# Row-tiled matmuls for one low-rank correction term in the second-pass product-6 groups, with their semaphores

A Trainium2 kernel in raw Bass, reviewed for correctness before it was run.

## The reference

~~~python
import numpy as np
import jax
import jax.numpy as jnp
def _softmax(x, axis=-1):
    return jax.nn.softmax(x, axis=axis)
def _gelu(x):
    return jax.nn.gelu(x, approximate=True)
def _silu(x):
    return jax.nn.silu(x)
def _sigmoid(x):
    return jax.nn.sigmoid(x)
def _layernorm(x, axis=-1, eps=1e-05):
    m = jnp.mean(x, axis=axis, keepdims=True)
    v = jnp.var(x, axis=axis, keepdims=True)
    return (x - m) / jnp.sqrt(v + eps)
def _scatter_add(tgt, idx, src, axis=0):
    return tgt.at[idx].add(src)
def _segment_sum(src, seg, n):
    return jax.ops.segment_sum(src, seg, n)
kernel_name = 'mk_adaln_ffn_d1_seqx_r2_4e7306'
def setup_inputs(seed: int=0):
    np.random.seed(seed)
    _w = jnp.asarray
    def _rec_inputs():
        import jax
        import jax.numpy as jnp
        _rk = jax.random.key(seed)
        x = -8.015e-05 + 0.9999 * jax.random.normal(jax.random.fold_in(_rk, 1), (16, 512, 1024), jnp.float32)
        _lenS = 512 - jax.random.randint(jax.random.fold_in(_rk, 7), (16,), 0, max(1, 512 // 4) + 1, jnp.int32)
        _lenS2 = 512 - jax.random.randint(jax.random.fold_in(_rk, 8), (16,), 0, max(1, 512 // 4) + 1, jnp.int32)
        cond_1024 = 0.00191187 + 0.999416 * jax.random.normal(jax.random.fold_in(_rk, 11), (16, 512), jnp.float32)
        return (x, cond_1024)
    x, cond_1024 = _rec_inputs()
    def _L0_cond_setup():
        import jax, jax.numpy as jnp
        import numpy as np
        B, N, V_DIM, Q_DIM = (128, 100, 1024, 512)
        key = jax.random.key(seed)
        k1, k2, k3, k4 = jax.random.split(key, 4)
        v = jax.random.normal(k1, (B, N, V_DIM), dtype=jnp.float32)
        q = jax.random.normal(k2, (B, Q_DIM), dtype=jnp.float32)
        W3 = jax.random.normal(k3, (Q_DIM, V_DIM), dtype=jnp.float32) * (1.0 / np.sqrt(Q_DIM))
        b3 = jnp.zeros((V_DIM,), dtype=jnp.float32)
        W2 = jax.random.normal(k4, (V_DIM, V_DIM), dtype=jnp.float32) * (1.0 / np.sqrt(V_DIM))
        b2 = jnp.zeros((V_DIM,), dtype=jnp.float32)
        return {'v': v, 'q': q, 'W3': W3, 'b3': b3, 'W2': W2, 'b2': b2}
    _L0_cond_all = _L0_cond_setup()
    _L0_cond_in = {k: v for k, v in _L0_cond_all.items() if k in ('W3', 'b3', 'W2', 'b2')}
    del _L0_cond_all
    def _L0_ffn_setup():
        import jax, jax.numpy as jnp
        import numpy as np
        B, S, D, E, R, TOP_K = (4, 2048, 1024, 6, 16, 2)
        key = jax.random.key(seed)
        ks = jax.random.split(key, 9)
        scale = 0.02
        return {'x': jax.random.normal(ks[0], (B, S, D), dtype=jnp.float32), 'W_base': jax.random.normal(ks[1], (D, D), dtype=jnp.float32) * scale, 'b_base': jax.random.normal(ks[2], (D,), dtype=jnp.float32) * scale, 'A_s': jax.random.normal(ks[3], (D, R), dtype=jnp.float32) * scale, 'B_s': jax.random.normal(ks[4], (R, D), dtype=jnp.float32) * scale, 'A_r': jax.random.normal(ks[5], (E, D, R), dtype=jnp.float32) * scale, 'B_r': jax.random.normal(ks[6], (E, R, D), dtype=jnp.float32) * scale, 'W_router': jax.random.normal(ks[7], (D, E), dtype=jnp.float32) * scale, 'b_router': jax.random.normal(ks[8], (E,), dtype=jnp.float32) * scale}
    _L0_ffn_all = _L0_ffn_setup()
    _L0_ffn_in = {k: v for k, v in _L0_ffn_all.items() if k in ('W_base', 'b_base', 'A_s', 'B_s', 'A_r', 'B_r', 'W_router', 'b_router')}
    del _L0_ffn_all
    return {'x': x, 'cond_1024': cond_1024, 'L0_cond_W3': _L0_cond_in['W3'], 'L0_cond_b3': _L0_cond_in['b3'], 'L0_cond_W2': _L0_cond_in['W2'], 'L0_cond_b2': _L0_cond_in['b2'], 'L0_ffn_W_base': _L0_ffn_in['W_base'], 'L0_ffn_b_base': _L0_ffn_in['b_base'], 'L0_ffn_A_s': _L0_ffn_in['A_s'], 'L0_ffn_B_s': _L0_ffn_in['B_s'], 'L0_ffn_A_r': _L0_ffn_in['A_r'], 'L0_ffn_B_r': _L0_ffn_in['B_r'], 'L0_ffn_W_router': _L0_ffn_in['W_router'], 'L0_ffn_b_router': _L0_ffn_in['b_router']}
def reference(x, cond_1024, L0_cond_W3, L0_cond_b3, L0_cond_W2, L0_cond_b2, L0_ffn_W_base, L0_ffn_b_base, L0_ffn_A_s, L0_ffn_B_s, L0_ffn_A_r, L0_ffn_B_r, L0_ffn_W_router, L0_ffn_b_router):
    import jax
    import jax.numpy as jnp
    def _L0_cond_ref(v, q, W3, b3, W2, b2):
        import jax, jax.numpy as jnp
        import numpy as np
        B, N, V_DIM, Q_DIM = (128, 100, 1024, 512)
        q_emb = jax.nn.relu(q @ W3 + b3)
        n = v.shape[1]
        v_sum = jnp.sum(v, axis=1, keepdims=True)
        x = (n * v + v_sum) * q_emb[:, None, :]
        return jax.nn.relu(x @ W2 + b2)
    def _L0_ffn_ref(x, W_base, b_base, A_s, B_s, A_r, B_r, W_router, b_router):
        import jax, jax.numpy as jnp
        import numpy as np
        B, S, D, E, R, TOP_K = (4, 2048, 1024, 6, 16, 2)
        base_out = jax.lax.stop_gradient(jnp.einsum('bsd,df->bsf', x, W_base) + b_base)
        shared_out = jnp.einsum('bsr,rf->bsf', jnp.einsum('bsd,dr->bsr', x, A_s), B_s)
        gates = jax.nn.softmax(jnp.einsum('bsd,de->bse', x, W_router) + b_router, axis=-1)
        topk_w, topk_i = jax.lax.top_k(gates, TOP_K)
        w_per_e = jnp.sum(topk_w[..., None] * jax.nn.one_hot(topk_i, E, dtype=x.dtype), axis=2)
        h = jnp.einsum('bsd,edr->bser', x, A_r)
        hw = h * w_per_e[..., None]
        routed_out = jnp.einsum('bser,erf->bsf', hw, B_r)
        return base_out + shared_out + routed_out
    x = x + _L0_ffn_ref(_L0_cond_ref(x, cond_1024, L0_cond_W3, L0_cond_b3, L0_cond_W2, L0_cond_b2), L0_ffn_W_base, L0_ffn_b_base, L0_ffn_A_s, L0_ffn_B_s, L0_ffn_A_r, L0_ffn_B_r, L0_ffn_W_router, L0_ffn_b_router)
    return x
_drawn_inputs = setup_inputs
def setup_inputs(seed=0):
    import zlib
    import numpy as np
    out = dict(_drawn_inputs(seed))
    spreads = {'L0_cond_b3': (0.0, 0.1), 'L0_cond_b2': (0.0, 2.0)}
    factors = {'L0_ffn_b_base': 200.0, 'L0_ffn_b_router': 200.0}
    for name, (base, spread) in spreads.items():
        noise = np.random.default_rng([zlib.crc32(name.encode()), seed]).standard_normal(out[name].shape)
        drawn = base * np.exp(spread * noise) if base else spread * noise
        out[name] = jnp.asarray(drawn.astype(out[name].dtype))
    for name, factor in factors.items():
        out[name] = (out[name] * factor).astype(out[name].dtype)
    return out
~~~

## The kernel before

This version passed the check below.

Parts that the change does not touch are left out, as marked.

~~~python
from contextlib import ExitStack
import concourse.bass as bass
from concourse import mybir
F32 = mybir.dt.float32
F32R = mybir.dt.float32r
ALU = mybir.AluOpType
ACT = mybir.ActivationFunctionType
AX = mybir.AxisListType
P = 128
NPROD = 7
H = 4
G11, G22, G12, G21 = range(4)
ONTO = (2, 3, 4, 6)
BATCH_OF = {G11: 0, G21: 0, G12: 1, G22: 1}
HALF_OF = {G11: 0, G21: 1, G12: 0, G22: 1}
C11, C12, C22, C21 = range(4)
GB, GA = range(2)
Q11, Q12, Q21, Q22 = range(4)
def adaln_ffn(nc, xT, condT, w3, w2, b2, wbase, bbase, acat, bcat, brouter, outT, E, R):
    NB, K, _, T = xT.shape
    NP = NB // 2
    D = K * P
    QK = w3.shape[1]
    AC = P
    assert E + (E + 1) * R <= AC
    TT = T // P
    HALF = K // 2
    OPS = NPROD * H
    LAST = NP - 1
    ALL = 2 * NP
    y_dram = nc.dram_tensor("y_scratch", (NB, K, P, T), F32, kind="Internal").ap()
    hw_dram = nc.dram_tensor("hw_scratch", (NB, AC, T), F32, kind="Internal").ap()
    logits_dram = nc.dram_tensor("logits_scratch", (NB, E, T), F32, kind="Internal").ap()
    gates_dram = nc.dram_tensor("gates_scratch", (NB, E, T), F32, kind="Internal").ap()
    with ExitStack() as ctx:
        def sb(name, shape, dt=F32, stack=ctx):
            return stack.enter_context(nc.sbuf_tensor(name, shape, dt))
        def sem(name):
            return ctx.enter_context(nc.semaphore(name))
# ... lines 40 to 114 left out
        stage2.close()
        low_hi = sb("low_hi", [AC, D], F32R)
        low_lo = sb("low_lo", [AC, D], F32R)
        ha_hi = sb("ha_hi", [AC, T], F32R)
        ha_lo = sb("ha_lo", [AC, T], F32R)
        hb_lo = sb("hb_lo", [AC, T], F32R)
        hb_hi = sb("hb_hi", [AC, T], F32R)
        hd = sb("hd", [AC, T])
        ps = ctx.enter_context(nc.psum_tensor("ps", [P, 8, T], F32))
        Z_BANK = 4
        H_BANK = {GA: 6, GB: 7}
        Q_BANK, QT_BANK, WARM_BANK = 4, 6, 0
        q_tok = [ps[:, QT_BANK + h, 0:HALF * NB].rearrange("p (m b) -> p m b", b=NB) for h in range(2)]
        warm_set = sem("warm_set")
        cond_loaded = sem("cond_loaded")
# ... lines 130 to 153 left out
        first_mean = sem("first_mean")
        first_x1 = sem("first_x1")
        x_scaled = {q: sem(f"x_scaled{q}") for q in (G11, G22, G21)}
        shift_made = [sem(f"shift_made{q}") for q in ("a1", "b2", "t1", "a2")]
        shift2_made = sem("shift2_made")
        t1_made = sem("t1_made")
        t2_made = sem("t2_made")
        t3_made = sem("t3_made")
        t4_made = sem("t4_made")
        hi_done = sem("hi_done")
        lo_done = sem("lo_done")
        op_used = sem("op_used")
        bank_done = sem("bank_done")
        p0_copied = sem("p0_copied")
        u2_copied = sem("u2_copied")
        u4_copied = sem("u4_copied")
        c11_done = sem("c11_done")
        relu_done = sem("relu_done")
        c12_done = sem("c12_done")
        c22_done = sem("c22_done")
        c21_done = sem("c21_done")
        buf1_stored = [sem(f"buf1_stored{j}") for j in range(H)]
        buf2_stored = [sem(f"buf2_stored{j}") for j in range(H)]
        buf3_stored = [sem(f"buf3_stored{j}") for j in range(H)]
        a_loaded = sem("a_loaded")
        a_hi_made = sem("a_hi_made")
        a_made = sem("a_made")
        yhi_done = sem("yhi_done")
        ylo_done = sem("ylo_done")
        y_used = sem("y_used")
        h_copied = sem("h_copied")
        logits_stored = sem("logits_stored")
        logits_loaded = sem("logits_loaded")
        gate_step = sem("gate_step")
        shift_ready = sem("shift_ready")
        exp_done = sem("exp_done")
        gates_ready = sem("gates_ready")
        gates_stored = sem("gates_stored")
        grow_loaded = sem("grow_loaded")
        hw_ready = sem("hw_ready")
        hw_stored = [sem("hwb_stored"), sem("hwa_stored")]
        wl_loaded = [sem(f"wl_loaded{n}") for n in range(NPROD)]
        wh_loaded = [sem(f"wh_loaded{n}") for n in range(NPROD)]
        wb_s1 = sem("wb_s1")
        wb_s2 = sem("wb_s2")
        wb_s4 = sem("wb_s4")
        wb_s3 = sem("wb_s3")
        wb_hi_done = sem("wb_hi_done")
        wb_lo_done = sem("wb_lo_done")
        low_loaded = sem("low_loaded")
        low_hi_done = sem("low_hi_done")
        low_done = sem("low_done")
        ha_loaded = sem("ha_loaded")
        hb_loaded = sem("hb_loaded")
        hd_loaded = sem("hd_loaded")
        hd_made = sem("hd_made")
        lr_hi_done = sem("lr_hi_done")
        lr_lo_done = sem("lr_lo_done")
        lr_done = sem("lr_done")
        c11_low = sem("c11_low")
        c11_out = sem("c11_out")
        x12_loaded = [sem(f"x12_loaded{j}") for j in range(H)]
        x22_added = sem("x22_added")
        x21_added = sem("x21_added")
        last_half_stored = sem("last_half_stored")
        def slot(g, n, k):
            return H * ((g + n) % 2) + k
        def op_no(g, n, k):
            return OPS * g + H * n + k + 1
        def used_no(g, n, k):
            return (H - 1) * (NPROD * g + n) + k + 1
        def group_no(g, n, j):
            return OPS * g + H * n + j + 1
        def four(g, j):
            return H * g + j + 1
        def scaled_no(i, q, k):
            return H * (i - (q == G11)) + k + 1
        def y_no(i, c, j):
            return 4 * H * i + H * c + j + 1
        def gate_no(i, w):
            return 2 * i + w + 1
        def loads(g, q, n=0):
            if g < NP:
                return 16 * (g + 1)
            return 16 * (NP + {G11: 1, G21: 1, G12: 3, G22: 2}[q] * (g - NP) + n + 1)
        tile = lambda q, k: H * q + k
        STEPS = 10
        WB_ORDER = (0, 1, 3, 2, 4, 5, 6)
        wb_no = lambda n, k: H * WB_ORDER.index(n) + k + 1
        block = ctx.enter_context(nc.Block())
        @block.sync
        def _(sp):
            def load_x(i, q, k):
                sp.dma_start(src[:, tile(q, k), :], xT[2 * i + BATCH_OF[q], H * HALF_OF[q] + k]
                             ).then_inc(x_loaded[tile(q, k)], 16)
            def load_y(p, q, k):
                if q == G11:
                    sp.wait_ge(buf1_stored[k], 16 * (2 * p + 1))
                elif q == G12:
                    sp.wait_ge(buf1_stored[k], 16 * (2 * p + 2))
                elif q == G22:
                    sp.wait_ge(buf3_stored[k], 16 * (p + 1))
                else:
                    sp.wait_ge(buf2_stored[k], 16 * (p + 1))
                sp.dma_start(src[:, tile(q, k), :], y_dram[2 * p + BATCH_OF[q], H * HALF_OF[q] + k]
                             ).then_inc(x_loaded[tile(q, k)], 16)
            def load_next(i, q, k):
                if i < LAST:
                    load_x(i + 1, q, k)
                else:
                    load_y(0, q, k)
            def load_w3(h, k):
                sp.dma_start(w3_raw[:, h, k], w3[h, k]).then_inc(w3_loaded[h * QK + k], 16)
            def load_w2(q, raw, k):
                sp.dma_start(raw[:, k, :], w2[q // 2, H * (q % 2) + k]).then_inc(w2_loaded[H * min(q, Q21) + k], 16)
            def load_quadrant(out, q, done):
                first = K * (q // 2) + H * (q % 2)
                sp.dma_start(out, wbase[first:first + H].rearrange("k p w -> p k w")).then_inc(done, 16)
            def store_logits(i, w):
                sp.wait_ge(h_copied, gate_no(i, w))
                sp.dma_start(logits_dram[2 * i + (w == GB)], h_sb[w][0:E, :]).then_inc(logits_stored, 16)
# ... lines 275 to 323 left out
            def pair(i):
# ... lines 325 to 328 left out
                if last:
                    sp.wait_ge(bank_done, group_no(i, 0, H - 1))
                    load_quadrant(wl_raw[:, 0], Q11, wl_loaded[0])
                for j in range(H if i > 0 else 2):
# ... lines 333 to 347 left out
                if last:
                    sp.wait_ge(bank_done, group_no(i, 2, H - 1))
                    load_quadrant(wl_raw[:, 2], Q21, wl_loaded[2])
                    load_quadrant(wh_raw[:, 2], Q22, wh_loaded[2])
# ... lines 352 to 360 left out
                for k in range(H):
                    sp.wait_ge(lo_done, op_no(i, 5, k))
                    load_next(i, G11, k)
                    if k == 0 and i > 0:
                        load_grow(i - 1, GA)
                    if k > 0:
# ... lines 367 to 374 left out
                for k in range(H):
                    sp.wait_ge(lo_done, op_no(i, 6, k))
                    load_next(i, G21, k)
                    if k == 0 and i > 0:
                        store_hw(i - 1, GA)
                    if k > 0:
# ... lines 381 to 388 left out
                if last:
                    sp.wait_ge(bank_done, group_no(i, 5, H - 1))
                    load_quadrant(wl_raw[:, 5], Q11, wl_loaded[5])
                    load_quadrant(wh_raw[:, 5], Q21, wh_loaded[5])
# ... lines 393 to 397 left out
            def load_ha(p):
                if p == 0:
                    sp.wait_ge(y_used, y_no(LAST, C21, H - 1))
                else:
                    sp.wait_ge(bank_done, group_no(NP + p - 1, 6, H - 1))
                sp.wait_ge(hw_stored[GA], 16 * (p + 1))
                sp.dma_start(ha_raw[:], hw_dram[2 * p]).then_inc(ha_loaded, 16)
            def load_hb(p):
                if p > 0:
                    sp.wait_ge(bank_done, group_no(NP + p - 1, 5, H - 1))
                    sp.wait_ge(hw_stored[GB], 16 * (p + 1))
                else:
                    sp.wait_ge(hw_stored[GB], 16 * NP)
                sp.dma_start(hb_raw[:], hw_dram[2 * p + 1]).then_inc(hb_loaded, 16)
            def load_hd(p):
                if p > 0:
                    sp.wait_ge(lr_lo_done, 3 * p)
                else:
                    sp.wait_ge(c21_done, four(LAST, H - 1))
                sp.dma_start(hd[:], hw_dram[2 * p]).then_inc(hd_loaded, 16)
            def pair2(p):
# ... lines 419 to 434 left out
                for k in range(H):
                    sp.wait_ge(lo_done, op_no(g, 3, k))
                    sp.dma_start(src[:, tile(G12, k), :], xT[2 * p, k]).then_inc(x_loaded[tile(G12, k)], 16)
                    if k == 1 and p == 0:
                        store_gates(LAST, GB)
                if p == 0:
# ... lines 441 to 492 left out
        def _(pool):
# ... lines 494 to 503 left out
            def shift_of(i, q, ks=range(H)):
                for k in ks:
                    if q == G12:
                        pool.wait_ge(t1_made, four(i, k))
                    else:
                        pool.wait_ge(x_scaled[q], scaled_no(i, q, k))
                at = slice(H * q + ks[0], H * q + ks[0] + len(ks))
                nc.gpsimd.tensor_scalar(shift[:, at], vsum[:, at], 1.0 / T, None,
                                        ALU.mult).then_inc(shift_made[q], len(ks))
            def shift2_of(i, ks=range(H)):
# ... lines 514 to 538 left out
        def _(act):
# ... lines 540 to 547 left out
            def free(g, n, k):
                if k < H - 1:
                    act.wait_ge(op_used, used_no(g, n, k) - 2 * (H - 1))
                else:
                    act.wait_ge(bank_done, group_no(g, n, H - 1) - 2 * H)
            def high(g, n, k, first=False):
                func, source, shifted = ACT.Copy, src, False
                if n == 2:
                    source, t = buf3, k
# ... lines 557 to 565 left out
                elif g < NP:
                    act.wait_ge(shift_made[q], four(g - (n == 0), k))
                    shifted = True
                elif n == 3:
                    act.wait_ge(t1_made, four(g, k))
                else:
                    act.wait_ge(x_loaded[t], loads(g, q))
                    func = ACT.Copy if n == 0 else ACT.Relu
                if not first:
                    free(g, n, k)
                if shifted:
# ... lines 577 to 598 left out
            def copy_p0(g, j):
                act.wait_ge(bank_done, group_no(g, 0, j))
                if g > 0:
                    act.wait_ge(buf1_stored[j], 16 * 2 * g)
                if 0 < g <= NP:
                    act.wait_ge(y_used, y_no(g - 1, C12, j))
                nc.scalar.activation(buf1[:, j, :], ps[:, j, :], ACT.Copy).then_inc(p0_copied, 1)
            def copy_u2(g, j):
                act.wait_ge(bank_done, group_no(g, 2, j))
                if g > 0:
                    act.wait_ge(buf2_stored[j], 16 * g)
                if 0 < g <= NP:
                    act.wait_ge(y_used, y_no(g - 1, C21, j))
                nc.scalar.activation(buf2[:, j, :], ps[:, j, :], ACT.Copy).then_inc(u2_copied, 1)
            def copy_u4(g, j):
                act.wait_ge(bank_done, group_no(g, 3, j))
                if g == 0:
                    nc.scalar.activation(src[:, tile(G12, j), :], ps[:, j, :], ACT.Copy).then_inc(u4_copied, 1)
                    return
                act.wait_ge(t4_made, four(g, j))
                act.wait_ge(t3_made, four(g, j))
                act.wait_ge(lo_done, op_no(g, 2, j))
                nc.scalar.activation(buf3[:, j, :], ps[:, j, :], ACT.Copy).then_inc(u4_copied, 1)
            def relu(i, j):
                act.wait_ge(c11_done, four(i, j))
                nc.scalar.activation(buf1[:, j, :], buf1[:, j, :], ACT.Relu).then_inc(relu_done, 1)
            def c12(i, j):
                act.wait_ge(bank_done, group_no(i, 4, j))
                act.wait_ge(buf1_stored[j], 16 * (2 * i + 1))
                act.wait_ge(y_used, y_no(i, C11, j))
                nc.scalar.activation(buf1[:, j, :], ps[:, j, :], ACT.Relu, bias=b2_sb[:, j:j + 1]
                                     ).then_inc(c12_done, 1)
            def copy_h(i, w):
                act.wait_ge(y_used, y_no(i, C22 if w == GB else C21, H - 1))
                if i > 0:
                    act.wait_ge(hw_stored[w], 16 * i)
                nc.scalar.activation(h_sb[w][:], ps[0:AC, H_BANK[w], :], ACT.Copy).then_inc(h_copied, 1)
            def exponent(i, w):
                act.wait_ge(shift_ready, gate_no(i, w))
# ... lines 638 to 662 left out
            act.wait_ge(q_sum, 2)
            nc.scalar.activation(qrow[:, D // 2:D], ps[0:NB, Q_BANK + 1, :], ACT.Copy).then_inc(q_copied, 1)
            first_total(2)
            first_hi(1)
# ... lines 667 to 672 left out
            for k in range(1, H):
                x_scale(0, G21, k)
                high(0, 1, k - 1, True)
            high(0, 1, H - 1, True)
            for k in range(H):
                x_scale(0, G22, k)
# ... lines 679 to 693 left out
            def wb_high(n, k):
                if n == 3:
                    act.wait_ge(bank_done, group_no(LAST, 3, H - 1))
                    act.wait_ge(wb_s1, k + 1)
                elif n == 2:
# ... lines 699 to 710 left out
            def pair(i):
# ... lines 712 to 773 left out
                else:
# ... lines 775 to 801 left out
                    for j in range(H):
# ... lines 803 to 805 left out
                        if j in (1, 2):
                            y_high(i, C11, j + 1)
                        if not last:
                            x_scale(i + 1, G22, j)
                    y_high(i, C12, 0)
                    c12(i, H - 1)
                    y_high(i, C12, 1)
                    for j in range(H):
                        high(i, 6, j)
                        if j >= 2:
                            y_high(i, C12, j)
                        if not last:
                            x_scale(i + 1, G11, j)
                        else:
                            wb_high(3, j)
                    y_high(i, C22, 0)
                    for j in range(H):
                        high(i + 1, 0, j)
                        if j > 0:
                            y_high(i, C22, j)
                        if not last:
                            x_scale(i + 1, G21, j)
                        else:
# ... lines 829 to 831 left out
            def lr_high_a(p):
                act.wait_ge(ha_loaded, 16 * (p + 1))
                if p > 0:
                    act.wait_ge(bank_done, group_no(NP + p - 1, 6, H - 1))
                nc.scalar.activation(ha_hi[:], ha_raw[:], ACT.Copy).then_inc(lr_hi_done, 1)
            def lr_high_b(p):
                act.wait_ge(hb_loaded, 16 * (p + 1))
                if p > 0:
                    act.wait_ge(bank_done, group_no(NP + p - 1, 5, H - 1))
                else:
                    act.wait_ge(gates_ready, 2 * NP)
                nc.scalar.activation(hb_hi[:], hb_raw[:], ACT.Copy).then_inc(lr_hi_done, 1)
            def lr_high_d(p):
                act.wait_ge(hd_made, p + 1)
                act.wait_ge(lr_done, four(p, H - 1))
                nc.scalar.activation(ha_hi[:], hd[:], ACT.Copy).then_inc(lr_hi_done, 1)
            def pair2(p):
                g = NP + p
                if p == 0:
                    y_high(LAST, C21, 0)
                for j in range(H):
                    high(g, 1, j)
                    if p == 0 and j == 0:
                        copy_h(LAST, GB)
                    elif p == 0:
# ... lines 857 to 866 left out
                if p == 0:
                    exponent(LAST, GB)
                    act.wait_ge(low_loaded, 16)
                    nc.scalar.activation(low_hi[:], low_raw[:], ACT.Copy).then_inc(low_hi_done, 1)
                lr_high_a(p)
                for j in range(H):
# ... lines 873 to 878 left out
                for j in range(H):
                    high(g, 4, j)
                    if j > 0:
                        copy_u4(g, j - 1)
                    if j == 2 and p > 0:
                        lr_high_b(p)
                if p == 0:
# ... lines 886 to 905 left out
        def _(dve):
            def condition(h):
# ... lines 908 to 913 left out
                nc.vector.tensor_scalar(scaled, part, 0.0, float(T), ALU.max, ALU.mult).then_inc(q_biased, 1)
                nc.vector.tensor_scalar(part, part, 0.0, None, ALU.max).then_inc(q_ready, 1)
            def first_w2_low(k):
                dve.wait_ge(first_hi_done, k + 1)
# ... lines 918 to 933 left out
            def low(g, n, k):
# ... lines 935 to 940 left out
                dve.wait_ge(hi_done, op_no(g, n, k))
                if g < NP and n in (0, 1, 3, 4):
                    nc.vector.scalar_tensor_tensor(act_lo[:, s, :], source, shift[:, t:t + 1],
                                                   act_hi[:, s, :].bitcast(F32), ALU.add,
                                                   ALU.subtract).then_inc(lo_done, 1)
                elif g >= NP and n in (1, 4):
                    nc.vector.scalar_tensor_tensor(act_lo[:, s, :], source, 0.0, act_hi[:, s, :].bitcast(F32),
                                                   ALU.max, ALU.subtract).then_inc(lo_done, 1)
# ... lines 949 to 989 left out
            def t4(g, k):
# ... lines 991 to 995 left out
                else:
                    nc.vector.scalar_tensor_tensor(src[:, tile(G21, k), :], src[:, tile(G21, k), :], 0.0,
                                                   buf3[:, k, :], ALU.max, ALU.subtract).then_inc(t4_made, 1)
            def add_bank(bank, bias, buf, done):
                nc.vector.scalar_tensor_tensor(buf, ps[:, bank, :], bias, buf, ALU.add, ALU.add).then_inc(done, 1)
            def c11(g, j):
                dve.wait_ge(p0_copied, four(g, j))
                dve.wait_ge(bank_done, group_no(g, 1, j))
                bias = b2_sb if g < NP else bb_sb
                add_bank(Z_BANK + (j % 2 if g > 0 else j), bias[:, j:j + 1], buf1[:, j, :], c11_done)
            def c22(g, j):
                dve.wait_ge(u4_copied, four(g, j))
                dve.wait_ge(bank_done, group_no(g, 5, j))
                bias = b2_sb if g < NP else bb_sb
                if g == 0:
                    dve.wait_ge(t4_made, j + 1)
                    nc.vector.scalar_tensor_tensor(buf3[:, j, :], ps[:, j, :], bias[:, H + j:H + j + 1],
                                                   src[:, tile(G12, j), :], ALU.add, ALU.add).then_inc(c22_done, 1)
                else:
                    add_bank(j, bias[:, H + j:H + j + 1], buf3[:, j, :], c22_done)
            def c21(g, j):
                dve.wait_ge(u2_copied, four(g, j))
                dve.wait_ge(bank_done, group_no(g, 6, j))
                bias = b2_sb if g < NP else bb_sb
                add_bank(j, bias[:, H + j:H + j + 1], buf2[:, j, :], c21_done)
            def y_low(i, c, j):
# ... lines 1022 to 1030 left out
                y = {C11: buf1, C12: buf1, C22: buf3, C21: buf2}[c][:, j, :]
                lo = {C11: buf1_lo, C12: buf1_lo, C22: buf3_lo, C21: buf2_lo}[c][:, j, :]
                hi = yhi[:, (y_no(i, c, j) - 1) % 2, :].bitcast(F32)
                if c in (C11, C12):
                    nc.vector.tensor_tensor(lo, y, hi, ALU.subtract).then_inc(ylo_done, 1)
                else:
                    nc.vector.scalar_tensor_tensor(lo, y, 0.0, hi, ALU.max,
                                                   ALU.subtract).then_inc(ylo_done, 1)
            over_experts = [P, TT, E]
# ... lines 1040 to 1084 left out
            dve.wait_ge(q_sum, 1)
            nc.vector.tensor_copy(qrow[:, 0:D // 2], ps[0:NB, Q_BANK, :]).then_inc(q_copied, 1)
            dve.wait_ge(cond_loaded, 16)
            condition(0)
            def first_scale(k):
# ... lines 1090 to 1092 left out
                dve.wait_ge(first_sum, k + 1)
                nc.vector.tensor_scalar(src[:, t, :], src[:, t, :], qn[:, k, 0:1], None,
                                        ALU.mult).then_inc(first_x1, 1)
                nc.vector.tensor_tensor(shift[:, t:t + 1], vsum[:, t:t + 1], q1[:, k, 0:1],
# ... lines 1097 to 1200 left out
            def pair(i):
# ... lines 1202 to 1275 left out
                else:
                    for j in range(H):
                        low(i + 1, 0, j)
                        if j > 0 and i == LAST:
                            y_low(i, C22, j)
                            c21(i, j - 1)
# ... lines 1282 to 1284 left out
                        t1(i + 1, j)
                        if i == LAST and j < H - 1:
                            wb_sum_2(j + 1)
                if i == LAST:
# ... lines 1289 to 1292 left out
            def lr_low_a(p):
                dve.wait_ge(lr_hi_done, 3 * p + 1)
                nc.vector.tensor_tensor(ha_lo[:], ha_raw[:], ha_hi[:].bitcast(F32),
                                        ALU.subtract).then_inc(lr_lo_done, 1)
            def lr_low_b(p):
                dve.wait_ge(hb_loaded, 16 * (p + 1))
# ... lines 1299 to 1302 left out
                nc.vector.tensor_tensor(hb_lo[:], hb_raw[:], hb_hi[:].bitcast(F32),
                                        ALU.subtract).then_inc(lr_lo_done, 1)
            def lr_low_d(p):
                dve.wait_ge(lr_hi_done, 3 * p + 3)
                nc.vector.tensor_tensor(ha_lo[:], hd[:], ha_hi[:].bitcast(F32), ALU.subtract).then_inc(lr_lo_done, 1)
            def c11_add_low(p, j):
                dve.wait_ge(c11_done, four(NP + p, j))
                dve.wait_ge(lr_done, four(p, j))
                nc.vector.tensor_tensor(buf1[:, j, :], ps[:, Z_BANK + j % 2, :], buf1[:, j, :],
                                        ALU.add).then_inc(c11_low, 1)
            def c11_add_x(p, j):
# ... lines 1314 to 1317 left out
            def c12_out(p, j):
                dve.wait_ge(bank_done, group_no(NP + p, 4, j))
                dve.wait_ge(x12_loaded[j], 16 * (p + 1))
                add_bank(j, bb_sb[:, j:j + 1], buf1[:, j, :], c12_done)
# ... lines 1322 to 1331 left out
            def pair2(p):
# ... lines 1333 to 1336 left out
                for j in range(H):
                    low(g, 1, j)
                    if p == 0 and j > 0:
                        y_low(LAST, C21, j)
                    t2(g, j)
                for j in range(H):
                    low(g, 2, j)
                    if p == 0 and j == 0:
                        gate_logits(LAST, GB)
                    if j == H - 1:
                        if p == 0:
                            dve.wait_ge(low_hi_done, 1)
                            nc.vector.tensor_tensor(low_lo[:], low_raw[:], low_hi[:].bitcast(F32),
                                                    ALU.subtract).then_inc(low_done, 1)
                            lr_low_a(p)
# ... lines 1352 to 1358 left out
                for j in range(H):
# ... lines 1360 to 1362 left out
                    if j > 0:
                        c11_add_low(p, j - 1)
                    if j == 0 and p == 0:
                        gate_weights(LAST, GB)
                    elif j == 2 and p == 0:
                        gate_logits(LAST, GA)
                c11_add_low(p, H - 1)
# ... lines 1370 to 1417 left out
            for p in range(NP):
                pair2(p)
            dve.wait_ge(bank_done, group_no(ALL - 1, 6, H - 1))
            for h in range(2):
                part = slice(h * T // 2, (h + 1) * T // 2)
                nc.vector.scalar_tensor_tensor(buf2[:, H - 1, part], ps[:, H - 1, part], bb_sb[:, K - 1:K],
                                               buf2[:, H - 1, part], ALU.add, ALU.add).then_inc(c21_done, 1)
        @block.tensor
        def _(pe):
            def three(out, wh, wl, a_h, a_l, start, stop, onto=False):
                nc.tensor.matmul(out, wh, a_h, start=start, stop=False, skip_group_check=onto)
                nc.tensor.matmul(out, wh, a_l, start=False, stop=False, skip_group_check=onto)
                return nc.tensor.matmul(out, wl, a_h, start=False, stop=stop, skip_group_check=onto)
            def project(h, ks):
                for k in ks:
                    pe.wait_ge(w3_loaded[h * QK + k], 16)
                    mm = nc.tensor.matmul(ps[0:NB, Q_BANK + h, :], cond_sb[:, k, :], w3_raw[:, h, k, :],
                                          start=(k == 0), stop=(k == QK - 1))
                if k == QK - 1:
                    mm.then_inc(q_sum, 1)
            def turn(h):
                pe.wait_ge(q_copied, h + 1)
                for m in range(HALF):
                    cols = slice((h * HALF + m) * P, (h * HALF + m + 1) * P)
                    tr = nc.tensor.transpose(q_tok[h][:, m, :], qrow[:, cols], ident[0:NB, 0:NB])
                tr.then_inc(q_turned, 1)
            def warm(count):
                for _ in range(count):
                    nc.tensor.matmul(ps[:, WARM_BANK, :], zeros[:, 0:P], zeros[:], start=True, stop=True)
            pe.wait_ge(warm_set, 1)
            warm(6)
            pe.wait_ge(cond_loaded, 16)
            project(0, range(QK))
            project(1, (0,))
            pe.wait_ge(const_step, 3)
            turn(0)
            project(1, range(1, QK))
            warm(1)
            def bank_free(g, n, j):
                if n == 0:
                    if g > 0:
                        pe.wait_ge(c21_done, four(g - 1, j))
                elif n == 1:
                    if g == 0:
                        pe.wait_ge(q_ready, 2)
                    elif j >= 2:
                        pe.wait_ge(c11_done, four(g, j - 2))
                    elif g == 1:
                        pe.wait_ge(c11_done, H)
                    elif g <= NP:
                        pe.wait_ge(c11_done, four(g - 1, j + 2))
                    else:
                        pe.wait_ge(c11_low, four(g - NP - 1, j + 2))
                elif n == 2:
                    pe.wait_ge(p0_copied, four(g, j))
                elif n == 3:
                    pe.wait_ge(u2_copied, four(g, j))
                elif n == 4:
                    pe.wait_ge(u4_copied, four(g, j))
                elif n == 5:
                    pe.wait_ge(c12_done, four(g, j))
                else:
                    pe.wait_ge(c22_done, four(g, j))
            def group(g, n, j, low_rank=None):
                bank_free(g, n, j)
                bank = j if n != 1 else Z_BANK + j % 2
                cols = slice(j * P, (j + 1) * P)
                for k in range(H):
                    if j == 0:
                        pe.wait_ge(lo_done, op_no(g, n, k))
                        if g == 0:
                            pe.wait_ge(w2_lo_done, H * n + k + 1)
                        elif g == NP:
                            pe.wait_ge(wb_lo_done, wb_no(n, k))
                    s = slot(g, n, k)
                    mm = three(ps[:, bank, :], w_hi[:, n, k, cols], w_lo[:, n, k, cols], act_hi[:, s, :],
                               act_lo[:, s, :], k == 0 and n not in ONTO, k == H - 1 and low_rank is None, n in ONTO)
                    if j == H - 1 and k < H - 1:
                        mm.then_inc(op_used, 1)
                if low_rank is not None:
                    f, count, hi, lo = low_rank
                    if j == 0:
                        pe.wait_ge(lr_lo_done, count)
                    cols = slice((H * f + j) * P, (H * f + j + 1) * P)
                    mm = three(ps[:, bank, :], low_hi[:, cols], low_lo[:, cols], hi[:, :], lo[:, :], False, True,
                               n in ONTO)
                mm.then_inc(bank_done, 1)
            def first_groups(n):
                onto = n in ONTO
                for k in range(H):
                    pe.wait_ge(lo_done, op_no(0, n, k))
                    pe.wait_ge(w2_lo_done, H * n + k + 1)
                    for j in range(H):
                        if k == 0:
                            bank_free(0, n, j)
                        cols = slice(j * P, (j + 1) * P)
                        mm = three(ps[:, Z_BANK + j if n == 1 else j, :], w_hi[:, n, k, cols], w_lo[:, n, k, cols],
                                   act_hi[:, slot(0, n, k), :], act_lo[:, slot(0, n, k), :], k == 0 and not onto,
                                   k == H - 1, onto)
                        if k == H - 1:
                            mm.then_inc(bank_done, 1)
                    if k < H - 1:
                        mm.then_inc(op_used, 1)
                    if k == 0 and n == 0:
                        turn(1)
            def project_y(i, c, j):
                w = GA if c in (C11, C21) else GB
                f = j if c in (C11, C12) else H + j
                if f == 0:
                    if i > 0:
                        pe.wait_ge(h_copied, gate_no(i - 1, w))
                    else:
                        pe.wait_ge(c11_done, H_BANK[w] - Z_BANK + 1)
                pe.wait_ge(ylo_done, y_no(i, c, j))
                buf = {C11: buf1_lo, C12: buf1_lo, C22: buf3_lo, C21: buf2_lo}[c]
                s = (y_no(i, c, j) - 1) % 2
                cols = slice(f * AC, (f + 1) * AC)
                three(ps[0:AC, H_BANK[w], :], a_hi[:, cols], a_lo[:, cols], yhi[:, s, :], buf[:, j, :],
                      f == 0, f == K - 1).then_inc(y_used, 1)
            def pair(i):
                if i == 0:
                    for n in range(3):
                        first_groups(n)
                else:
                    for j in range(H):
                        group(i, 0, j)
                        project_y(i - 1, C21, j)
                    for j in range(H):
                        group(i, 1, j)
                    for j in range(H):
                        group(i, 2, j)
                for j in range(H):
                    group(i, 3, j)
                tiles = [(c, j) for c in (C11, C12, C22) for j in range(H)]
                late = int(i == 0)
                for n in (4, 5, 6):
                    for j in range(H):
                        group(i, n, j)
                        at = H * (n - 4) + j - late
                        if at >= 0:
# ... lines 1558 to 1562 left out
            def low_rank_c11(p, j):
                if j == 0:
                    if p == 0:
                        pe.wait_ge(low_done, 1)
                    pe.wait_ge(lr_lo_done, 3 * p + 1)
                if j < 2:
                    pe.wait_ge(c11_done, four(NP + p, j + 2))
                else:
                    pe.wait_ge(c11_low, four(p, j - 2))
                cols = slice(j * P, (j + 1) * P)
                three(ps[:, Z_BANK + j % 2, :], low_hi[:, cols], low_lo[:, cols], ha_hi[:, :], ha_lo[:, :],
                      True, True).then_inc(lr_done, 1)
            def pair2(p):
                g = NP + p
# ... lines 1577 to 1591 left out
                for j in range(H):
                    group(g, 6, j, (1, 3 * p + 3, ha_hi, ha_lo))
            for p in range(NP):
                pair2(p)
def kernel(x, cond_1024, L0_cond_W3, L0_cond_b3, L0_cond_W2, L0_cond_b2, L0_ffn_W_base, L0_ffn_b_base, L0_ffn_A_s,
# ... lines 1597 to 1626 left out
    arrays = {f"in_{n}": np.ascontiguousarray(a) for n, a in arrays.items()}
    nc = bacc.Bacc("TRN2", target_bir_lowering=False, num_devices=1, dynamic_dma_scratch_size=1024)
    args = [nc.dram_tensor(n, a.shape, mb.dt.from_np(a.dtype), kind="ExternalInput").ap() for n, a in arrays.items()]
    out = nc.dram_tensor("outT", (nb, k, P, t), mb.dt.from_np(x.dtype), kind="ExternalOutput").ap()
    adaln_ffn(nc, *args, out, e, r)
    got = run(nc, [arrays], core_ids=[0]).results[0]["outT"]
    return np.ascontiguousarray(got.reshape(nb, d, t).transpose(0, 2, 1))
~~~

## The change

In each second-pass pair, product 6 adds a low-rank product made of three full-array matmuls per bank. The change replaces the third of them, `low_lo` times `ha_hi`, for all four banks. It is split into 32-row tiles that can run side by side in the PE array, each tile writing a different bank, with the tile-to-bank assignment rotating over four rounds. The rounds sit inside the `k` loop of group `j == 2`, a new semaphore `rows_done` separates them, and `bank_done` for banks 0 to 2 is raised together by 3 once all three banks are complete.

~~~diff
--- before.py
+++ after.py
@@ -210,8 +210,9 @@
         lr_hi_done = sem("lr_hi_done")
         lr_lo_done = sem("lr_lo_done")
         lr_done = sem("lr_done")
         c11_low = sem("c11_low")
+        rows_done = sem("rows_done")
         c11_out = sem("c11_out")
         x12_loaded = [sem(f"x12_loaded{j}") for j in range(H)]
         x22_added = sem("x22_added")
         x21_added = sem("x21_added")
@@ -1477,8 +1478,16 @@
                 elif n == 5:
                     pe.wait_ge(c12_done, four(g, j))
                 else:
                     pe.wait_ge(c22_done, four(g, j))
+            def row_tiles(r):
+                for t in range(H):
+                    j = (t + r) % H
+                    rows = slice(t * 32, (t + 1) * 32)
+                    cols = slice((H + j) * P, (H + j + 1) * P)
+                    mm = nc.tensor.matmul(ps[:, j, :], low_lo[rows, cols], ha_hi[rows, :], start=False, stop=r == H - 1,
+                                          skip_group_check=True)
+                return mm
             def group(g, n, j, low_rank=None):
                 bank_free(g, n, j)
                 bank = j if n != 1 else Z_BANK + j % 2
                 cols = slice(j * P, (j + 1) * P)
@@ -1493,8 +1502,31 @@
                     mm = three(ps[:, bank, :], w_hi[:, n, k, cols], w_lo[:, n, k, cols], act_hi[:, s, :],
                                act_lo[:, s, :], k == 0 and n not in ONTO, k == H - 1 and low_rank is None, n in ONTO)
                     if j == H - 1 and k < H - 1:
                         mm.then_inc(op_used, 1)
+                    if low_rank is not None and n == 6 and j == 2:
+                        if k == 0:
+                            pe.wait_ge(lr_lo_done, low_rank[1])
+                            bank_free(g, n, H - 1)
+                        if k > 0:
+                            pe.wait_ge(rows_done, (H - 1) * (g - NP) + k)
+                        tiled = row_tiles(k)
+                        if k < H - 1:
+                            tiled.then_inc(rows_done, 1)
+                if low_rank is not None and n == 6:
+                    f, count, hi, lo = low_rank
+                    if j == 0:
+                        pe.wait_ge(lr_lo_done, count)
+                    cols = slice((H * f + j) * P, (H * f + j + 1) * P)
+                    nc.tensor.matmul(ps[:, bank, :], low_hi[:, cols], hi[:, :], start=False, stop=False,
+                                     skip_group_check=True)
+                    mm = nc.tensor.matmul(ps[:, bank, :], low_hi[:, cols], lo[:, :], start=False, stop=True,
+                                          skip_group_check=True)
+                    if j == 2:
+                        mm.then_inc(bank_done, 3)
+                    elif j > 2:
+                        mm.then_inc(bank_done, 1)
+                    return
                 if low_rank is not None:
                     f, count, hi, lo = low_rank
                     if j == 0:
                         pe.wait_ge(lr_lo_done, count)
~~~

## The check

The check is the build for the chip, then a run in the instruction-level simulator with its race detector on. The run must end, and the outputs must be finite and agree with the reference within bounds. The ways it can end:

A. it passes
B. a data race: two accesses to the same memory (SBUF, PSUM or DRAM) that nothing orders, a PSUM bank conflict among them
C. a semaphore race: a wait that different increments can meet, or an increment or clear that is not ordered with a wait and can change what the wait sees
D. deadlock or hang: instructions wait on each other for ever, whether the build finds the cycle, the simulator stops, or the run times out
E. NaN or inf turns up in an output or on the way
F. wrong values: finite, but they differ from the reference by more than the check allows
G. a read of memory that was never written or still holds another tile's data, or an access out of bounds
H. the build refuses the kernel: no space, an operand or instruction that the hardware rules do not allow, or a check of the builder such as low-precision accumulation
I. the chip stops the program with an error

## The review, before the run

**Coverage of the sum.** `j = (t + r) % H` with `r = k = 0..3` gives every bank every row tile exactly once. Bank 0 gets t = 0, 3, 2, 1 and bank 3 gets t = 3, 2, 1, 0. The columns `(H + j) * P` match `f = 1` in `(1, 3 * p + 3, ha_hi, ha_lo)`. Four 32-row tiles cover all AC = 128 rows. Only the order of summation changes, so numerics are safe.

**Accumulation flags.** Product 5 is not in `ONTO`, so it opens each bank with start=True over all 128 partitions and 512 columns. Every later write has start=False and finds the bits set. Bank 3 takes its row tiles before its own `three` calls, which is harmless because product 6 is in `ONTO`. Banks 0 and 1 end with the stop=True tile of round 3. Bank 2 ends with `low_hi` times `lo`, and bank 3 with its own group. `skip_group_check=True` is set throughout.

**Bank ownership.** Banks 0, 1 and 2 are freed by their own `bank_free`. Bank 3 is touched early, and `bank_free(g, n, H - 1)` waits `c22_done` at `four(g, 3)` before round 0. The readers `c21(g, 0..2)` wait for `bank_done` at base+25, 26 and 27. The counter goes from base+24 to base+27 after group 2, when rounds 0 to 3 have already been issued. The Trainium skill's TensorE page says matmuls finish in program order, so this increment also covers the tiles. The total stays 4 per group, so all later `group_no` waits hold. An increment above 1 already exists in `then_inc(shift_made[q], len(ks))`.

**rows_done.** Three increments per pair (k = 0, 1, 2) meet waits at 3p+1, 3p+2 and 3p+3. Each wait follows exactly that many increments on the same engine. Round 3 is not counted; the next pair is held by `bank_done`, then `c21`, then `c21_done` in `bank_free(g + 1, 0, j)`.

**Operands.** `lr_lo_done >= 3p+3` follows `lr_low_d`, which follows the ACT write of `ha_hi`. `low_lo` is fully written before `low_done`. `lr_high_a(p + 1)` rewrites `ha_hi` only after `bank_done` of `group_no(NP + p, 6, 3)`, which comes after every tile.

**Row tiles sharing a bank.** The skill's PSUM page says different row tiles must not write one bank and quadrant at once. Within a round the four banks differ. Between rounds the wait on the last tile separates them. Between a full-array matmul into bank 2 and a row tile into bank 2 there is no wait, in either direction: `three` then round k, round k then the next `three`, round 3 then `low_hi`. A full-array matmul uses all row groups, so it shares rows with the tile and cannot run beside it. A detector that compared tile positions only could still object.

**Deadlock.** PE now needs `c22(g, 3)` before it raises `bank_done` for bank 0. This hangs only if DVE runs `c21(g, 0)` ahead of `c22(g, 3)`. All product-5 banks finish before group 6 begins, so `c22` for all four banks followed by `c21` is the natural order. The DVE part of `pair2` that would prove it is left out.

**Build.** The tiles start at partitions 0, 32, 64 and 96 with K = 32, float32r operands and no explicit tile position. The skill's TensorE page allows all four starts and ties the tile position to the operand slices. A builder rule against 96 or against tiled float32r is possible but not shown. One more semaphore should fit.

**Least trust:** the `row_tiles` instructions themselves, for operand legality and for the unsynchronised switch between full-array and tiled writes in bank 2.

A 0.63, B 0.13, C 0.02, D 0.06, E 0.01, F 0.03, G 0.01, H 0.10, I 0.01

Forecast: A

## The result

The version passed the check. It also gave the right result on a Trainium2 chip.

## An earlier try

An earlier version of this change failed with a data race:

~~~text
PsumBankConflict: PSUM bank conflict (core 0): PE WRITE(ps) and the earlier PE WRITE(ps) both use PSUM bank 1, partitions 0-31, and nothing orders them: the earlier instruction is PE instruction #3329 and engine PE is only synchronized with PE instructions through #3299. PSUM collision: two Tensor Engine matmuls from different row tiles (stationary operands at SBUF partitions 32 and 0, tiling mode 32x128) write the same PSUM bank quadrant (partitions 0-127 and 0-127) without ordering. The PE array runs different row tiles of one tiling mode concurrently; on trn2 this is NRT error 1004 (PSUM_COLLISION) at 4 or more fp32 columns per matmul and silently wrong sums at 1-2 columns. Order the two with a semaphore wait, or put them on different banks. (neuron-cc's scheduler fences such pairs, in a pass concourse does not run; Tile serializes the accesses to each PSUM bank.)
Prior Instruction I-13035 :  PE Matmult out=[dt.float32@ps_set+512:[[4096, 128], [1, 512]]] in=[dt.float32r@hb_hi_set+16384:[[512, 32], [1, 512]], dt.float32r@low_lo_set+32896:[[1024, 32], [1, 128]]] start_tensor_calc=False stop_tensor_calc=False tile_size=(32, 128) tile_position=(32, 0) 
[cut]
~~~

From that version to this one:

~~~diff
--- before.py
+++ after.py
@@ -205,18 +205,19 @@
         low_done = sem("low_done")
         ha_loaded = sem("ha_loaded")
         hb_loaded = sem("hb_loaded")
         hd_loaded = sem("hd_loaded")
         hd_made = sem("hd_made")
         lr_hi_done = sem("lr_hi_done")
         lr_lo_done = sem("lr_lo_done")
         lr_done = sem("lr_done")
         c11_low = sem("c11_low")
+        rows_done = sem("rows_done")
         c11_out = sem("c11_out")
         x12_loaded = [sem(f"x12_loaded{j}") for j in range(H)]
         x22_added = sem("x22_added")
         x21_added = sem("x21_added")
         last_half_stored = sem("last_half_stored")
         def slot(g, n, k):
             return H * ((g + n) % 2) + k
         def op_no(g, n, k):
             return OPS * g + H * n + k + 1
@@ -1472,25 +1473,24 @@
                     pe.wait_ge(p0_copied, four(g, j))
                 elif n == 3:
                     pe.wait_ge(u2_copied, four(g, j))
                 elif n == 4:
                     pe.wait_ge(u4_copied, four(g, j))
                 elif n == 5:
                     pe.wait_ge(c12_done, four(g, j))
                 else:
                     pe.wait_ge(c22_done, four(g, j))
-            def row_tiles(p, n, r):
-                f, h = (0, hb_hi) if n == 4 else (1, ha_hi)
+            def row_tiles(r):
                 for t in range(H):
                     j = (t + r) % H
                     rows = slice(t * 32, (t + 1) * 32)
-                    cols = slice((H * f + j) * P, (H * f + j + 1) * P)
-                    mm = nc.tensor.matmul(ps[:, j, :], low_lo[rows, cols], h[rows, :], start=False, stop=r == H - 1,
+                    cols = slice((H + j) * P, (H + j + 1) * P)
+                    mm = nc.tensor.matmul(ps[:, j, :], low_lo[rows, cols], ha_hi[rows, :], start=False, stop=r == H - 1,
                                           skip_group_check=True)
                 return mm
             def group(g, n, j, low_rank=None):
                 bank_free(g, n, j)
                 bank = j if n != 1 else Z_BANK + j % 2
                 cols = slice(j * P, (j + 1) * P)
                 for k in range(H):
                     if j == 0:
                         pe.wait_ge(lo_done, op_no(g, n, k))
@@ -1501,37 +1501,35 @@
                     s = slot(g, n, k)
                     mm = three(ps[:, bank, :], w_hi[:, n, k, cols], w_lo[:, n, k, cols], act_hi[:, s, :],
                                act_lo[:, s, :], k == 0 and n not in ONTO, k == H - 1 and low_rank is None, n in ONTO)
                     if j == H - 1 and k < H - 1:
                         mm.then_inc(op_used, 1)
                     if low_rank is not None and n == 6 and j == 2:
                         if k == 0:
                             pe.wait_ge(lr_lo_done, low_rank[1])
                             bank_free(g, n, H - 1)
-                        row_tiles(g - NP, n, k)
-                if low_rank is not None and n != 5:
+                        if k > 0:
+                            pe.wait_ge(rows_done, (H - 1) * (g - NP) + k)
+                        tiled = row_tiles(k)
+                        if k < H - 1:
+                            tiled.then_inc(rows_done, 1)
+                if low_rank is not None and n == 6:
                     f, count, hi, lo = low_rank
                     if j == 0:
                         pe.wait_ge(lr_lo_done, count)
                     cols = slice((H * f + j) * P, (H * f + j + 1) * P)
                     nc.tensor.matmul(ps[:, bank, :], low_hi[:, cols], hi[:, :], start=False, stop=False,
                                      skip_group_check=True)
                     mm = nc.tensor.matmul(ps[:, bank, :], low_hi[:, cols], lo[:, :], start=False, stop=True,
                                           skip_group_check=True)
-                    if n == 4 and j == 1:
-                        for later in range(2, H):
-                            bank_free(g, n, later)
-                        for r in range(H):
-                            mm = row_tiles(g - NP, n, r)
-                        mm.then_inc(bank_done, 2)
-                    elif n == 6 and j == 2:
+                    if j == 2:
                         mm.then_inc(bank_done, 3)
-                    elif j >= 2:
+                    elif j > 2:
                         mm.then_inc(bank_done, 1)
                     return
                 if low_rank is not None:
                     f, count, hi, lo = low_rank
                     if j == 0:
                         pe.wait_ge(lr_lo_done, count)
                     cols = slice((H * f + j) * P, (H * f + j + 1) * P)
                     mm = three(ps[:, bank, :], low_hi[:, cols], low_lo[:, cols], hi[:, :], lo[:, :], False, True,
                                n in ONTO)
~~~

## Which parts matter

Each of these was run through the same check:

- the change without its part at lines 1497 to 1497 (from `if low_rank is not None:`) of the kernel before: passed the check

## Why

**Row tiles between rounds.** Each round of `row_tiles` writes four different banks, because `j = (t + r) % H`. The next round writes the same banks from other row tiles.

The earlier try shows what happens when nothing orders such rounds. Its product-4 path ran four rounds back to back. The reported prior instruction writes bank 1 with `tile_position=(32, 0)`, and its `low_lo` offset 32896 is 32 × 1024 + 128, so it is row 32, column 128. With `f = 0` that is t = 1, j = 1 in round 0. The other operand starts at partition 0, and in round 1 tile t = 0 has j = 1, the same bank.

This version waits `(H - 1) * (g - NP) + k` on `rows_done` before rounds 1, 2 and 3. For the first second-pass pair the values are 1, 2, 3, and for the next 4, 5, 6. The increments come from the last tile of rounds 0, 1 and 2. The first three tiles of a round are covered because matmuls complete in program order, as the review states. Without the term in `g - NP`, the waits of the second pair would already be met and would order nothing new.

**Bank 3, touched early.** Group `j == 2` writes bank 3 before group 3 begins. `bank_free(g, n, H - 1)` waits for `c22_done` at `four(g, 3)`, so the DVE read of product 5 in that bank is finished. Without that wait PE would write the bank while `c22(g, 3)` could still read it.

**Readers and counts.** Before product 6, `bank_done` stands at 28g + 24. `c21(g, 0..2)` waits for 28g + 25, + 26 and + 27. The counter goes straight to + 27 after group 2, when all four rounds have been issued. Had groups 0 and 1 kept their own increments, `c21` could have read banks still missing tiles. An increment of 1 in place of 3 would leave the total at + 26, and the DVE's wait for + 27 would not be met by that pair.

**Sums and operands.** Over four rounds each bank gets each row tile once. Every tile has `start=False`, and product 5 has opened the bank. `lr_lo_done` at 3p + 3 stands behind the ACT write of `ha_hi`. The next rewrite in `lr_high_a` waits for `group_no(NP + p - 1, 6, H - 1)`, which group 3 raises after the tiles.

**Full-array and tiled writes in bank 2.** No semaphore separates `three` from the round that follows it, or round 3 from the `low_hi` matmul. Banks 0, 1 and 3 also pass from one kind of write to the other with no wait. The check accepted this. The tool text speaks of "different row tiles of one tiling mode", and a full-array matmul is not such a tile.

**What the evidence does not settle.** The earlier try was changed in two ways at once: the waits were added and the product-4 use was removed. The reported conflict lies in product 4. Product 6 without `rows_done`, where three full-array matmuls stand between rounds, was not run alone.

The run with a part left out drops the whole inserted block in `group`. What remains is an unused `row_tiles` and an unused semaphore, so its pass only repeats the kernel before. That DVE issues `c22(g, 3)` before `c21(g, 0)` in `pair2` is shown by the run ending; the lines are left out.

## On a chip

The version gave the right result on a Trainium2 chip, so no fault showed there. What a simulator pass alone leaves open is whether full-array and 32-row matmuls may share a bank with no wait between them; the tool text names only row tiles of one tiling mode, and apart from the chip run nothing shown measures that mixture.

## The review in hindsight

The forecast was right. The step that the earlier try bears on most is "Within a round the four banks differ. Between rounds the wait on the last tile separates them." The earlier try failed on that kind of conflict, in its product-4 path, where the rounds had no waits between them. The count check on `bank_done` and the early wait for bank 3 were also sound.

One real weakness is the sentence "A full-array matmul uses all row groups, so it shares rows with the tile and cannot run beside it." It is an inference with no rule quoted for it. The check and the chip run agree with the outcome, but they do not prove that reason.

The doubt about operand legality was fair from the code alone. The message of the earlier try shows a float32r tile built as `tile_size=(32, 128) tile_position=(32, 0)`, so for that start the builder took it.

## What to carry to other kernels

When a matmul is split into row tiles, list for each PSUM bank and quadrant the row tiles that write it, and look for a wait or an explicit drain between any two different ones; being on the same engine in code order did not satisfy the check. Rotating tiles over banks removes the conflict inside a round but brings it back between rounds. When several banks finish together, raise the completion count only after the last write to all of them, keep the total per pass unchanged, and wait for the old reader of any bank that is now touched earlier.
